# Gather-landing waits in the segment-max scan of a three-layer SAGE GNN kernel

A Trainium2 kernel in raw Bass, reviewed for correctness before it was run.

## The reference

~~~python
import numpy as np
import jax
import jax.numpy as jnp
def _softmax(x, axis=-1):
    return jax.nn.softmax(x, axis=axis)
def _gelu(x):
    return jax.nn.gelu(x, approximate=True)
def _silu(x):
    return jax.nn.silu(x)
def _sigmoid(x):
    return jax.nn.sigmoid(x)
def _layernorm(x, axis=-1, eps=1e-05):
    m = jnp.mean(x, axis=axis, keepdims=True)
    v = jnp.var(x, axis=axis, keepdims=True)
    return (x - m) / jnp.sqrt(v + eps)
def _scatter_add(tgt, idx, src, axis=0):
    return tgt.at[idx].add(src)
def _segment_sum(src, seg, n):
    return jax.ops.segment_sum(src, seg, n)
kernel_name = 'mk_gnn_preln_d1_gnn_r16_14283c'
def setup_inputs(seed: int=0):
    np.random.seed(seed)
    _w = jnp.asarray
    def _rec_inputs():
        import jax
        import jax.numpy as jnp
        _gk = jax.random.key(seed)
        x = -0.000202 + 1 * jax.random.normal(jax.random.fold_in(_gk, 1), (6250, 128), jnp.float32)
        src = jax.random.randint(jax.random.fold_in(_gk, 2), (200000,), 0, 6250, jnp.int32)
        dst = jnp.minimum((6250 * jax.random.uniform(jax.random.fold_in(_gk, 3), (200000,)) ** 2.0).astype(jnp.int32), 99999)
        _o = jnp.argsort(dst, stable=True)
        src = src[_o]
        dst = dst[_o]
        return (x, src, dst)
    x, src, dst = _rec_inputs()
    def _L0_gnn_setup():
        import jax, jax.numpy as jnp
        import numpy as np
        N = 3125
        E = 50000
        DIN = 128
        H = 256
        DOUT = 128
        NEG_SLOPE = 0.01
        def _lin(key, din, dout):
            return jax.random.normal(key, (din, dout), jnp.float32) * (1.0 / np.sqrt(din))
        def _sage_conv(x, src, dst, Wl, bl, Wr):
            agg = jax.ops.segment_max(x[src], dst, num_segments=x.shape[0])
            agg = jnp.where(jnp.isfinite(agg), agg, 0.0)
            return agg @ Wl + bl + x @ Wr
        key = jax.random.key(seed)
        ks = jax.random.split(key, 10)
        return {'x': jax.random.normal(ks[0], (N, DIN), jnp.float32), 'edge_index': jax.random.randint(ks[1], (2, E), 0, N, dtype=jnp.int64), 'Wl1': _lin(ks[2], DIN, H), 'bl1': jnp.zeros((H,), jnp.float32), 'Wr1': _lin(ks[3], DIN, H), 'Wl2': _lin(ks[4], H, H), 'bl2': jnp.zeros((H,), jnp.float32), 'Wr2': _lin(ks[5], H, H), 'Wl3': _lin(ks[6], H, DOUT), 'bl3': jnp.zeros((DOUT,), jnp.float32), 'Wr3': _lin(ks[7], H, DOUT)}
    _L0_gnn_all = _L0_gnn_setup()
    _L0_gnn_in = {k: v for k, v in _L0_gnn_all.items() if k in ('Wl1', 'bl1', 'Wr1', 'Wl2', 'bl2', 'Wr2', 'Wl3', 'bl3', 'Wr3')}
    del _L0_gnn_all
    return {'x': x, 'src': src, 'dst': dst, 'L0_gnn_Wl1': _L0_gnn_in['Wl1'], 'L0_gnn_bl1': _L0_gnn_in['bl1'], 'L0_gnn_Wr1': _L0_gnn_in['Wr1'], 'L0_gnn_Wl2': _L0_gnn_in['Wl2'], 'L0_gnn_bl2': _L0_gnn_in['bl2'], 'L0_gnn_Wr2': _L0_gnn_in['Wr2'], 'L0_gnn_Wl3': _L0_gnn_in['Wl3'], 'L0_gnn_bl3': _L0_gnn_in['bl3'], 'L0_gnn_Wr3': _L0_gnn_in['Wr3']}
def reference(x, src, dst, L0_gnn_Wl1, L0_gnn_bl1, L0_gnn_Wr1, L0_gnn_Wl2, L0_gnn_bl2, L0_gnn_Wr2, L0_gnn_Wl3, L0_gnn_bl3, L0_gnn_Wr3):
    import jax
    import jax.numpy as jnp
    def _L0_gnn_ref(x, edge_index, Wl1, bl1, Wr1, Wl2, bl2, Wr2, Wl3, bl3, Wr3):
        import jax, jax.numpy as jnp
        import numpy as np
        N = 3125
        E = 50000
        DIN = 128
        H = 256
        DOUT = 128
        NEG_SLOPE = 0.01
        def _lin(key, din, dout):
            return jax.random.normal(key, (din, dout), jnp.float32) * (1.0 / np.sqrt(din))
        def _sage_conv(x, src, dst, Wl, bl, Wr):
            agg = jax.ops.segment_max(x[src], dst, num_segments=x.shape[0])
            agg = jnp.where(jnp.isfinite(agg), agg, 0.0)
            return agg @ Wl + bl + x @ Wr
        src, dst = (edge_index[0], edge_index[1])
        h = jax.nn.leaky_relu(_sage_conv(x, src, dst, Wl1, bl1, Wr1), NEG_SLOPE)
        h = jax.nn.leaky_relu(_sage_conv(h, src, dst, Wl2, bl2, Wr2), NEG_SLOPE)
        h = jax.nn.leaky_relu(_sage_conv(h, src, dst, Wl3, bl3, Wr3), NEG_SLOPE)
        return h
    edge_index = jnp.stack([src, dst])
    h = jnp.maximum(_layernorm(x, axis=-1), 0.0)
    x = x + _L0_gnn_ref(h, edge_index, L0_gnn_Wl1, L0_gnn_bl1, L0_gnn_Wr1, L0_gnn_Wl2, L0_gnn_bl2, L0_gnn_Wr2, L0_gnn_Wl3, L0_gnn_bl3, L0_gnn_Wr3)
    return x
_drawn_inputs = setup_inputs
def setup_inputs(seed=0):
    import zlib
    import numpy as np
    out = dict(_drawn_inputs(seed))
    spreads = {'L0_gnn_bl1': (0.0, 0.27), 'L0_gnn_bl2': (0.0, 0.1), 'L0_gnn_bl3': (0.0, 0.285)}
    factors = {}
    for name, (base, spread) in spreads.items():
        noise = np.random.default_rng([zlib.crc32(name.encode()), seed]).standard_normal(out[name].shape)
        drawn = base * np.exp(spread * noise) if base else spread * noise
        out[name] = jnp.asarray(drawn.astype(out[name].dtype))
    for name, factor in factors.items():
        out[name] = (out[name] * factor).astype(out[name].dtype)
    return out
~~~

## The kernel before

This version failed with a semaphore race:

~~~text
SemaphoreRace: DVE (I-2790) waits for semaphore $122 landed0 >= 3520, which can be met by Pool (I-566) (incremented it to 3472), Pool (I-569) (incremented it to 3488), Pool (I-572) (incremented it to 3504), Pool (I-575) (incremented it to 3520) and also by Pool (I-578) (incremented it to 3536), Pool (I-581) (incremented it to 3552), Pool (I-584) (incremented it to 3568), Pool (I-587) (incremented it to 3584): on hardware the wait may pass after either.
~~~

Parts that the change does not touch are left out, as marked.

~~~python
from contextlib import ExitStack
import concourse.bass as bass
from concourse import mybir
ALU = mybir.AluOpType
ACT = mybir.ActivationFunctionType
AXIS = mybir.AxisListType
F32 = mybir.dt.float32
BF16 = mybir.dt.bfloat16
I32 = mybir.dt.int32
U32 = mybir.dt.uint32
P = 128
BLOCKS = 7
BLOCK_COLS = 8
RING_COLS = BLOCKS * BLOCK_COLS
CHAINS = 4
RUNS = CHAINS * P
BANK = 512
GROUPS = RING_COLS // CHAINS
BLOCK_GROUPS = BLOCK_COLS // CHAINS
TURNS = 2 * GROUPS + 1
TAIL_TILES = 10
STORES = 5
ACT_TILES = 8
DMA = 16
LOWEST = -3.4028234663852886e38
TOP_EXPONENT = 0x7F000000
SLOPE = 0.01
EPS = 1e-5
NO_NODE = 1 << 20
TILE_MASK = 0x7FFFFF80
def gnn_program(nc, x, src, dst, weights, out):
    NODES, F_IN = x.shape
    RUN = src.shape[1]
    COLS = CHAINS * RUN
    TILES = NODES // P
    STEPS = -(-COLS // RING_COLS)
    LAST = COLS - (STEPS - 1) * RING_COLS
    TAIL_STEPS = TILES // TAIL_TILES
    PAIRS = TILES // 2
# ... lines 40 to 42 left out
    F_MAX = max(max(s) for s in shapes)
    KC_MAX = F_MAX // P
    NO_EDGES = P * COLS
    PATCHED = NO_EDGES + 1
    LOG_ROWS = PATCHED + RUNS
    SIGNED = STEPS * BLOCKS + 1
    assert TILES % 2 == 0 and PAIRS % STORES == 0 and (BLOCKS - 1) * BLOCK_COLS < LAST
    assert LAST % CHAINS == 0 and KC_MAX * RUNS <= 2 * BANK and CHAINS * F_MAX <= 2 * BANK
    def width(b, last):
        return max(0, min(BLOCK_COLS, LAST - b * BLOCK_COLS)) if last else BLOCK_COLS
    def used_blocks(last):
        return [b for b in range(BLOCKS) if width(b, last)]
    LANDED = [DMA * ((STEPS - 1) * BLOCK_COLS + width(b, True)) for b in range(BLOCKS)]
    LOGGED = [DMA * (STEPS - 1 + (width(b, True) > 0)) for b in range(BLOCKS)]
    tables = [nc.dram_tensor(f"features_{l}", (NODES, s[0]), F32).ap() for l, s in enumerate(shapes)]
    widths = sorted({s[0] for s in shapes})
    logs = {w: nc.dram_tensor(f"running_max_log_{w}", (LOG_ROWS, w), F32).ap() for w in widths}
    with ExitStack() as ctx:
        def sb(name, shape, dt=F32):
            return ctx.enter_context(nc.sbuf_tensor(name, shape, dt))
        def ps(name, shape, dt=F32):
            return ctx.enter_context(nc.psum_tensor(name, shape, dt))
        def sem(name):
            return ctx.enter_context(nc.semaphore(name))
# ... lines 67 to 81 left out
        PICK = CHAINS * 2 * P
# ... lines 83 to 86 left out
        not_below = sb("not_below", [P, CHAINS, 2 * P], BF16)
        stage = sb("stage", [P, BLOCKS, BLOCK_COLS], I32)
        end_row = sb("end_row", [P, TILES], I32)
        wl_sb, wr_sb, b_sb = [], [], []
# ... lines 91 to 156 left out
        gathers_open = sem("gathers_open")
        landed = [sem(f"landed{b}") for b in range(BLOCKS)]
        turn = sem("turn")
        block_scanned, restart_staged = sem("block_scanned"), sem("restart_staged")
# ... lines 161 to 180 left out
        BINS = NODES + 1
        SLOTS = BINS + P
        next_row = nc.dram_tensor("sort_next_row", (SLOTS, 1), F32).ap()
        sorted_src = nc.dram_tensor("sorted_src", (P * COLS, 1), I32).ap()
        sorted_dst = nc.dram_tensor("sorted_dst", (P * COLS, 1), I32).ap()
# ... lines 186 to 200 left out
        LAYERS = len(shapes)
        LOADS = 2 + 2 * CHAINS
        CONSTS = 15 + 2 * CHAINS
        PREP = 20 + 2 * CHAINS
        ENDS = 11
        N_WEIGHTS = 3 * LAYERS * DMA
        PER_OUT = PAIRS // STORES * DMA
        def log_block(l, step, b, columns):
            w = shapes[l][0]
            body = logs[w][0:P * COLS, :].rearrange("(p c) f -> p (c f)", p=P)
            return body[:, bass.ds((step * BLOCKS + b) * (BLOCK_COLS * w), columns * w)]
        def run_neighbours(runs):
            pairs = []
            for h in range(CHAINS):
                p0 = 0 if h else 1
                pairs.append((prev_last[p0:P, h:h + 1], runs[h * P + p0 - 1:h * P + P - 1, RUN - 1:RUN]))
                p1 = P - 1 if h == CHAINS - 1 else P
                pairs.append((next_first[0:p1, h:h + 1], runs[h * P + 1:h * P + p1 + 1, 0:1]))
            return pairs
        block = ctx.enter_context(nc.Block())
        @block.gpsimd
        def _(pool):
# ... lines 223 to 225 left out
            def sort_group(g, place):
                n = g + COLS if place else g
                pool.wait_ge(sort_free, n + 1)
                flat = dst.rearrange("r j -> (r j)")
# ... lines 230 to 278 left out
            for l, (w, _n) in enumerate(shapes):
                if l == 0:
                    pool.wait_ge(h0_stored, DMA * TAIL_STEPS)
                else:
                    for b in range(STORES):
                        pool.wait_ge(h_stored[b], PER_OUT * l)
                def gather(i, first, last):
                    for b in used_blocks(last):
                        pool.wait_ge(block_scanned, i * BLOCKS + (SIGNED * l + b + 1))
                        if not first:
                            pool.wait_ge(logged[b], i * DMA + LOGGED[b] * l)
                        pool.sem_inc(gathers_open, 1)
                        for u in range(width(b, last)):
                            c = b * BLOCK_COLS + u
                            pool.indirect_dma_start(
                                ring[:, c * w:(c + 1) * w], None, tables[l],
                                bass.IndirectOffsetOnAxis(
                                    ap=stage[:, b, u:u + 1].bitcast(U32), axis=0),
                            ).then_inc(landed[b], DMA)
                if l == 0:
                    gather(0, True, False)
                with pool.Fori(1 if l == 0 else 0, STEPS - 1) as i:
                    gather(i, False, False)
                gather(STEPS - 1, False, True)
# ... lines 303 to 320 left out
        def _(dve):
# ... lines 322 to 325 left out
            if COLS < STEPS * RING_COLS:
                dve.memset(edges[:, :, COLS:STEPS * RING_COLS], 0).then_inc(const_done, 1)
            else:
                dve.sem_inc(const_done, 1)
            dve.memset(incoming[:, :, :], LOWEST).then_inc(const_done, 1)
# ... lines 331 to 364 left out
                for k in range(own_share.start, own_share.stop):
                    dve.tensor_scalar(h0_all[:, k, :], x_all[:, k, :], rstd[:, k:k + 1], shift[:, k:k + 1],
                                      ALU.mult, ALU.add).then_inc(h0_scaled, 1)
                dve.wait_ge(h0_scaled, (TAIL_TILES - ACT_TILES) * (s + 1))
                dve.tensor_scalar(h0_all[:, own_share, :], h0_all[:, own_share, :], 0.0, None,
                                  ALU.max).then_inc(h0_rest_done, 1)
            for s in range(TAIL_STEPS):
                statistics(s)
                if s:
                    normalise(s - 1)
            normalise(TAIL_STEPS - 1)
            dve.wait_ge(edges_loaded, LOADS * DMA)
            scratch_runs = restart.rearrange("p (h j) -> p h j", h=CHAINS)
            dve.tensor_tensor(scratch_runs[:, :, 1:RUN], dst_runs[:, :, 1:RUN], dst_runs[:, :, 0:RUN - 1],
                              ALU.is_lt).then_inc(order_checked, 1)
            dve.tensor_tensor(scratch_runs[:, :, 0], dst_runs[:, :, 0], prev_last[:, :],
                              ALU.is_lt).then_inc(order_checked, 1)
            dve.wait_ge(order_checked, 2)
            dve.tensor_reduce(disorder[:, :], restart[:, :], AXIS.X, ALU.add).then_inc(order_checked, 1)
            def sort_group(g, place):
                n = g + COLS if place else g
                done = 5
                for k in range(3):
                    dve.wait_ge(sort_loaded[k], n * DMA + DMA)
                dve.tensor_scalar(s_key_row, s_dst_row, float(NODES), None, ALU.min).then_inc(sort_v, 1)
                dve.tensor_scalar(s_f[:, 0:1], s_int[:, 0:1], float(NODES), None, ALU.min).then_inc(sort_v, 1)
                dve.wait_ge(sort_v, n * done + 2)
                dve.tensor_copy(s_int[:, 2:3], s_f[:, 0:1]).then_inc(sort_keyed, 1)
                dve.tensor_scalar(s_equal, s_key_row, s_f[:, 0:1], None, ALU.is_equal).then_inc(sort_v, 1)
                dve.wait_ge(sort_v, n * done + 3)
                dve.scalar_tensor_tensor(out=s_prior, in0=lane[:, 0:P], scalar=part[:, 0:1], in1=s_equal,
                                         op0=ALU.is_lt, op1=ALU.mult).then_inc(sort_v, 1)
                dve.tensor_reduce(s_f[:, 3:4], s_equal, AXIS.X, ALU.add).then_inc(sort_v, 1)
                dve.wait_ge(sort_v, n * done + 5)
                dve.tensor_reduce(s_f[:, 2:3], s_prior, AXIS.X, ALU.add).then_inc(sort_w, 1)
                dve.wait_ge(sort_w, n * 4 + 1)
                dve.wait_ge(sort_fetched, n * DMA + DMA)
                dve.tensor_tensor(s_f[:, 4:5], s_f[:, 1:2], s_f[:, 3:4], ALU.add).then_inc(sort_w, 1)
                dve.tensor_tensor(s_int[:, 4:5], s_f[:, 1:2], s_f[:, 2:3], ALU.add).then_inc(sort_w, 1)
                dve.scalar_tensor_tensor(out=s_f[:, 5:6], in0=s_f[:, 2:3], scalar=1.0, in1=s_f[:, 3:4],
                                         op0=ALU.add, op1=ALU.is_equal).then_inc(sort_w, 1)
                dve.wait_ge(sort_w, n * 4 + 4)
                dve.tensor_scalar(s_f[:, 6:7], part[:, 0:1], float(BINS), None, ALU.add).then_inc(sort_x, 1)
                dve.wait_ge(sort_x, n * 3 + 1)
                dve.tensor_tensor(s_f[:, 7:8], s_f[:, 0:1], s_f[:, 6:7], ALU.subtract).then_inc(sort_x, 1)
                dve.wait_ge(sort_x, n * 3 + 2)
                dve.tensor_tensor(s_f[:, 7:8], s_f[:, 7:8], s_f[:, 5:6], ALU.mult).then_inc(sort_x, 1)
                dve.wait_ge(sort_x, n * 3 + 3)
                dve.tensor_tensor(s_int[:, 3:4], s_f[:, 7:8], s_f[:, 6:7], ALU.add).then_inc(sort_placed, 1)
                dve.wait_ge(sort_put[0], n * DMA + DMA)
                if place:
                    dve.wait_ge(sort_put[1], g * DMA + DMA)
                    dve.wait_ge(sort_put[2], g * DMA + DMA)
                dve.sem_inc(sort_free, 1)
            dve.wait_ge(order_summed, 1)
            dve.tensor_copy(unsorted[:, :], back_ps[:, 0:1]).then_inc(unsorted_known, 1)
            dve.wait_ge(unsorted_known, 1)
            with dve.If(dve.value_load(unsorted[0:1, 0:1], min_val=0, max_val=1 << 24)):
                dve.wait_ge(h0_stored, DMA * TAIL_STEPS)
                dve.memset(bin_counts, 0.0).then_inc(sort_bins, 1)
                dve.wait_ge(sort_done, DMA)
                dve.sem_inc(sort_free, 1)
                with dve.Fori(0, COLS) as g:
                    sort_group(g, False)
                dve.wait_ge(sort_done, 2 * DMA)
                dve.memset(bin_starts[:, 0:1], 0.0).then_inc(sort_bins, 1)
                dve.tensor_tensor_scan(bin_starts[:, 1:SLOTS], bin_counts[:, 0:SLOTS - 1],
                                       bin_counts[:, 0:SLOTS - 1], 0.0, ALU.add, ALU.max
                                       ).then_inc(sort_bins, 1)
                dve.wait_ge(sort_done, 3 * DMA)
                with dve.Fori(0, COLS) as g:
                    sort_group(g, True)
                dve.wait_ge(sort_done, DMA * (3 + LOADS))
            dve.tensor_copy(src_turns, src_runs.rearrange("p (h j) -> p h j", h=CHAINS)).then_inc(prep_done, 1)
            dve.wait_ge(prep_done, 1)
            dve.tensor_copy(stage[:, 0:BLOCKS - 1, :],
                            src_t[:, 0:(BLOCKS - 1) * BLOCK_COLS].rearrange("p (b u) -> p b u", u=BLOCK_COLS)
                            ).then_inc(block_scanned, BLOCKS - 1)
            scratch = restart[:, :].bitcast(I32)
            scratch_ints = scratch.rearrange("p (h j) -> p h j", h=CHAINS)
            dve.tensor_scalar(scratch, dst_t, P - 1, None, ALU.bitwise_and).then_inc(prep_done, 1)
            dve.tensor_copy(run_start[:, :], dst_runs[:, :, 0]).then_inc(prep_done, 1)
            dve.tensor_copy(bounds[:, 0, :], dst_runs[:, :, 0]).then_inc(prep_done, 1)
            dve.tensor_copy(bounds[:, 1, :], next_first[:, :]).then_inc(prep_done, 1)
            dve.wait_ge(prep_done, 5)
            dve.tensor_copy(dst_low[:, :, 0:RUN], scratch_ints).then_inc(prep_done, 1)
            dve.tensor_copy(dst_low[:, :, RUN + 2], scratch_ints[:, :, 0]).then_inc(prep_done, 1)
            dve.memset(bounds[0:1, 0, 0:1], -1.0).then_inc(prep_done, 1)
            dve.tensor_tensor(joins[:, :], dst_runs[:, :, 0], prev_last[:, :], ALU.is_equal).then_inc(prep_done, 1)
            dve.wait_ge(prep_done, 9)
            dve.tensor_scalar(scratch, dst_t, TILE_MASK, None, ALU.bitwise_and).then_inc(prep_done, 1)
            for e in range(2):
                dve.scalar_tensor_tensor(
                    out=pick_bounds[:, e, :].rearrange("p (i h) -> p i h", h=CHAINS),
                    in0=lane[:, 0:PAIRS].unsqueeze(2).to_broadcast([P, PAIRS, CHAINS]), scalar=-2.0 * P,
                    in1=bounds[:, e, :].unsqueeze(1).to_broadcast([P, PAIRS, CHAINS]),
                    op0=ALU.mult, op1=ALU.add).then_inc(prep_done, 1)
            dve.wait_ge(prep_done, 12)
            dve.tensor_copy(dst_high[:, :, 0:RUN], scratch_ints).then_inc(prep_done, 1)
            dve.tensor_copy(dst_high[:, :, RUN + 2], scratch_ints[:, :, 0]).then_inc(prep_done, 1)
            dve.wait_ge(prep_done, 14)
            for h in range(CHAINS):
                dve.tensor_scalar(scratch_runs[:, h, :], dst_runs[:, h, :], run_start[:, h:h + 1], None,
                                  ALU.is_equal).then_inc(prep_done, 1)
            dve.wait_ge(prep_done, 14 + CHAINS)
            dve.tensor_reduce(lead[:, :], scratch_runs, AXIS.X, ALU.add).then_inc(prep_done, 1)
            dve.wait_ge(prep_done, 15 + CHAINS)
            for h in range(CHAINS):
                dve.tensor_scalar(lead_row[:, h:h + 1], lead[:, h:h + 1], float(CHAINS), float(h - CHAINS),
                                  ALU.mult, ALU.add).then_inc(prep_done, 1)
            dve.scalar_tensor_tensor(out=passes[:, :], in0=lead[:, :], scalar=float(RUN),
                                     in1=joins[:, :], op0=ALU.is_equal, op1=ALU.mult).then_inc(prep_done, 1)
            dve.tensor_tensor(restart_turns[:, :, 1:RUN], dst_runs[:, :, 1:RUN], dst_runs[:, :, 0:RUN - 1],
                              ALU.not_equal).then_inc(prep_done, 1)
            dve.wait_ge(prep_done, 17 + 2 * CHAINS)
            dve.tensor_scalar(patch_row[:, :], lead_row[:, :], part[:, 1:2], None, ALU.add).then_inc(prep_done, 1)
            dve.tensor_scalar(restart_turns[:, :, 1:RUN], restart_turns[:, :, 1:RUN], LOWEST, None,
                              ALU.mult).then_inc(prep_done, 1)
            dve.memset(restart_turns[:, :, 0], LOWEST).then_inc(prep_done, 1)
            dve.wait_ge(prep_done, PREP)
            dve.tensor_copy(restart_ps, restart[:, 0:RING_COLS]).then_inc(restart_staged, 1)
            for h in range(CHAINS):
                dve.tensor_scalar(diag[:, 0, h, :], ident[:, :], joins[:, h:h + 1], None,
                                  ALU.mult).then_inc(join_diag, 1)
                dve.tensor_scalar(diag[:, 1, h, :], ident[:, :], passes[:, h:h + 1], None,
                                  ALU.mult).then_inc(join_diag, 1)
            dve.wait_ge(join_spread, 1)
            dve.tensor_scalar(join_row[:, :, :].rearrange("p a b -> p (a b)"), carry_ps[:, 0:2 * RUNS],
                              -LOWEST, LOWEST, ALU.mult, ALU.add).then_inc(join_diag, 1)
            for l, (w, n) in enumerate(shapes):
                kc = w // P
                def group(g):
                    at = g % GROUPS * CHAINS * w
                    return ring[:, at:at + CHAINS * w]
                across = [P, CHAINS, 2 * P]
                def pick_slot(i):
                    return picks[:, bass.ds(i * PICK, PICK)].rearrange("p (h v) -> p h v", h=CHAINS)
                def pick_from(i):
                    dve.tensor_tensor(pick_slot(i), lane[:, :].unsqueeze(1).to_broadcast(across),
                                      pick_bounds[:, 0, bass.ds(i * CHAINS, CHAINS)].unsqueeze(2).to_broadcast(across),
                                      ALU.is_ge).then_inc(pick_lower, 1)
                def pick_not_below(i):
                    dve.wait_ge(pick_ready, i + 1)
                    dve.tensor_tensor(not_below[:, :, :], lane[:, :].unsqueeze(1).to_broadcast(across),
                                      pick_bounds[:, 1, bass.ds(i * CHAINS, CHAINS)].unsqueeze(2).to_broadcast(across),
                                      ALU.is_ge).then_inc(pick_upper, 1)
                def pick_below(i):
                    dve.wait_ge(pick_lower, i + 1)
                    dve.wait_ge(pick_upper, i + 1)
                    dve.tensor_tensor(pick_slot(i), pick_slot(i), not_below[:, :, :],
                                      ALU.subtract).then_inc(pick_ready, 1)
                def stage_block(i, b, ahead):
                    dve.tensor_copy(stage[:, b, :],
                                    src_t[:, bass.ds((i + ahead) * RING_COLS + b * BLOCK_COLS, BLOCK_COLS)]
                                    ).then_inc(block_scanned, 1)
                def scan_step(i, last, picking):
                    groups = LAST // CHAINS if last else GROUPS
                    for g in range(groups):
                        b, k = divmod(g, BLOCK_GROUPS)
                        carried = TURNS if g == 0 else 0
                        dve.wait_ge(turn, carried + 2 * g)
                        dve.tensor_tensor(
                            sum_ps[:, 0:CHAINS * w].rearrange("p (h f) -> p h f", h=CHAINS),
                            group(g - 1).rearrange("p (h f) -> p h f", h=CHAINS),
                            restart_ps[:, g * CHAINS:(g + 1) * CHAINS].unsqueeze(2).to_broadcast([P, CHAINS, w]),
                            ALU.add).then_inc(turn, 1)
                        if g == groups - 1:
                            dve.wait_ge(turn, 2 * g + 1)
                            nxt = 0 if last else (i + 1) * RING_COLS
                            dve.tensor_copy(restart_ps, restart_all[:, bass.ds(nxt, RING_COLS)]).then_inc(turn, 1)
                        columns = CHAINS * (k + 1) if last else width(b, last)
                        if last or k == 0:
                            dve.wait_ge(landed[b], i * (DMA * BLOCK_COLS) + (LANDED[b] * l + DMA * columns))
                        dve.wait_ge(turn, carried + 2 * g + 1)
                        dve.tensor_tensor(group(g), sum_ps[:, 0:CHAINS * w], group(g), ALU.max).then_inc(turn, 1)
                        if k == 0:
                            dve.wait_ge(turn, carried + 2 * g + 1)
                            if b == 0:
                                dve.sem_inc(turn, -TURNS)
                                stage_block(i, BLOCKS - 1, 0)
                            elif last:
                                stage_block(0, b - 1, 0)
                            else:
                                stage_block(i, b - 1, 1)
                        elif picking and b == 1:
                            pick_from(i)
                        elif picking and b == 2:
                            pick_not_below(i)
                        elif picking and b == 3:
                            pick_below(i)
                    if last:
                        dve.wait_ge(turn, 2 * groups + 1)
                        dve.sem_inc(turn, -(2 * groups + 1))
                        dve.sem_inc(block_scanned, 1)
                def end_rows():
                    dve.wait_ge(below_counted, TILES + 2)
                    dve.wait_ge(run_kept, TILES)
                    of_run, of_chain, first = run_id[:, :, 0], run_id[:, :, 1], run_id[:, :, 2]
                    dve.tensor_tensor(own_edges[:, :], upto[:, :], below[:, :], ALU.subtract).then_inc(ends_step, 1)
                    dve.scalar_tensor_tensor(out=in_run[:, :], in0=of_run, scalar=float(COLS), in1=of_chain,
                                             op0=ALU.mult, op1=ALU.add).then_inc(ends_step, 1)
                    dve.scalar_tensor_tensor(out=in_patch[:, :], in0=of_run, scalar=float(CHAINS), in1=of_chain,
                                             op0=ALU.mult, op1=ALU.add).then_inc(ends_step, 1)
                    dve.tensor_tensor(leads_run[:, :], first, node[:, 0, :], ALU.is_equal).then_inc(ends_step, 1)
                    dve.wait_ge(ends_step, 4)
                    dve.scalar_tensor_tensor(out=in_run[:, :], in0=upto[:, :], scalar=CHAINS / 2, in1=in_run[:, :],
                                             op0=ALU.mult, op1=ALU.add).then_inc(ends_step, 1)
                    dve.wait_ge(ends_step, 5)
                    dve.tensor_scalar(in_run[:, :], in_run[:, :], float(COLS // 2 - CHAINS - NO_EDGES), None,
                                      ALU.add).then_inc(ends_step, 1)
                    dve.wait_ge(ends_step, 6)
                    dve.scalar_tensor_tensor(out=in_patch[:, :], in0=in_patch[:, :], scalar=float(PATCHED - NO_EDGES),
                                             in1=in_run[:, :], op0=ALU.add, op1=ALU.subtract).then_inc(ends_step, 1)
                    dve.wait_ge(ends_step, 7)
                    dve.tensor_tensor(in_patch[:, :], in_patch[:, :], leads_run[:, :], ALU.mult).then_inc(ends_step, 1)
                    dve.wait_ge(ends_step, 8)
                    dve.tensor_tensor(in_run[:, :], in_run[:, :], in_patch[:, :], ALU.add).then_inc(ends_step, 1)
                    dve.wait_ge(ends_step, 9)
                    dve.scalar_tensor_tensor(out=in_run[:, :], in0=own_edges[:, :], scalar=0.0,
                                             in1=in_run[:, :], op0=ALU.is_gt, op1=ALU.mult).then_inc(ends_step, 1)
                    dve.wait_ge(ends_step, 10)
                    dve.tensor_scalar(end_row[:, 0:TILES], in_run[:, :], float(NO_EDGES), None,
                                      ALU.add).then_inc(ends_step, 1)
                dve.wait_ge(const_done, CONSTS)
                if l == 0:
                    dve.sem_inc(pick_ready, 1)
                    dve.wait_ge(restart_staged, 1)
                    dve.wait_ge(h0_stored, DMA * TAIL_STEPS)
                dve.memset(group(GROUPS - 1), 0.0).then_inc(turn, TURNS)
                if l == 0:
                    with dve.Fori(0, PAIRS) as i:
                        scan_step(i, False, True)
                    with dve.Fori(PAIRS, STEPS - 1) as i:
                        scan_step(i, False, False)
                    end_rows()
                else:
                    with dve.Fori(0, STEPS - 1) as i:
                        scan_step(i, False, False)
                scan_step(STEPS - 1, True, False)
                dve.wait_ge(carry_turned, l + 1)
                dve.wait_ge(join_diag, 2 * CHAINS + 1)
                for c in range(kc):
                    dve.tensor_tensor_scan(carry_scan[:, c, :], join_row[:, 1, :],
                                           carry_ps[:, c * RUNS:(c + 1) * RUNS], 0.0,
                                           ALU.add, ALU.max).then_inc(join_step, 1)
                for c in range(kc):
                    before = sum(s[0] for s in shapes[:l]) // P
                    dve.wait_ge(join_step, before + c + 1)
                    dve.tensor_tensor(incoming[:, c, 1:RUNS], carry_scan[:, c, 0:RUNS - 1],
                                      join_row[:, 0, 1:RUNS], ALU.add).then_inc(incoming_ready, 1)
                dve.wait_ge(incoming_turned, l + 1)
                dve.wait_ge(patch_landed, DMA * CHAINS * (l + 1))
                dve.tensor_tensor(patch[:, 0:CHAINS * w], patch[:, 0:CHAINS * w], back_ps[:, 0:CHAINS * w],
                                  ALU.max).then_inc(patched, 1)
                def mask(q):
                    b = q % 3
                    dve.wait_ge(agg_turned, PAIRS * l + q + 1)
                    dve.tensor_scalar(finite[b][:, 0:2 * w], turn_ps[b][:, 0:2 * w].bitcast(I32),
                                      TOP_EXPONENT, TOP_EXPONENT, ALU.bitwise_and, ALU.bitwise_xor
                                      ).then_inc(mask_done, 1)
                def guard(q):
                    b = q % 3
                    dve.wait_ge(mask_done, PAIRS * l + q + 1)
                    dve.wait_ge(agg_zeroed, PAIRS * l + 3 + max(0, q - 2))
                    dve.sem_inc(guard_open, 1)
                    dve.copy_predicated(agg[b][:, 0:2 * w], finite[b][:, 0:2 * w], turn_ps[b][:, 0:2 * w]
                                        ).then_inc(agg_done, 1)
                def add_own(q):
                    b = q % 3
                    dve.wait_ge(z_ready, PAIRS * l + q + 1)
                    dve.tensor_tensor(z_sum[b][:, 0:2 * n], mm_ps[b][:, 0:2 * n],
                                      own[:, q * 2 * n:(q + 1) * 2 * n], ALU.add).then_inc(sum_done, 1)
                def leaky(q):
                    b = q % 3
                    kept = PER_OUT * l + DMA * (q // STORES)
                    dve.wait_ge(sum_done, PAIRS * l + q + 1)
                    if l < LAYERS - 1:
                        if kept:
                            dve.wait_ge(h_stored[q % STORES], kept)
                        dve.scalar_tensor_tensor(out=h_out[q % STORES][:, 0:2 * n], in0=z_sum[b][:, 0:2 * n],
                                                 scalar=SLOPE, in1=z_sum[b][:, 0:2 * n],
                                                 op0=ALU.mult, op1=ALU.max).then_inc(h_done, 1)
                    else:
                        dve.scalar_tensor_tensor(out=mm_ps[b][:, 0:2 * n], in0=z_sum[b][:, 0:2 * n],
                                                 scalar=SLOPE, in1=z_sum[b][:, 0:2 * n],
                                                 op0=ALU.mult, op1=ALU.max).then_inc(leaked, 1)
                def residual(q):
                    b = q % 3
                    dve.wait_ge(leaked, q + 1)
                    dve.wait_ge(h_stored[q % STORES], PER_OUT * l + DMA * (q // STORES))
                    dve.tensor_tensor(h_out[q % STORES][:, 0:2 * n], mm_ps[b][:, 0:2 * n],
                                      own[:, TILES * n + q * 2 * n:TILES * n + (q + 1) * 2 * n],
                                      ALU.add).then_inc(h_done, 1)
                dve.wait_ge(own_done, TILES * (l + 1))
                if l == LAYERS - 1:
                    dve.wait_ge(residual_loaded, DMA)
                for q in range(PAIRS + 2):
                    if q < PAIRS:
                        mask(q)
                    if q >= 2:
                        leaky(q - 2)
                    if q < PAIRS:
                        guard(q)
                    if 1 <= q <= PAIRS:
                        add_own(q - 1)
                    if q >= 2 and l == LAYERS - 1:
                        residual(q - 2)
        @block.tensor
        def _(pe):
            pe.sem_inc(below_counted, 2)
            pe.wait_ge(order_checked, 3)
            pe.matmul(back_ps[:, 0:1], ones[:, :], disorder[:, :], start=True, stop=True).then_inc(order_summed, 1)
            pe.wait_ge(join_diag, 2 * CHAINS)
            for f in range(2):
                for h in range(CHAINS):
                    mm = pe.matmul(carry_ps[:, (f * CHAINS + h) * P:(f * CHAINS + h + 1) * P], ones[:, :],
                                   diag[:, f, h, :], start=True, stop=True)
            mm.then_inc(join_spread, 1)
            pe.wait_ge(weights_loaded, N_WEIGHTS)
            pe.wait_ge(join_diag, 2 * CHAINS + 1)
            for l, (w, n) in enumerate(shapes):
                kc = w // P
                def own_turn(j, p):
                    pe.wait_ge(in_loaded[p], j * DMA + DMA * (PAIRS * l + 1))
                    for c in range(kc):
                        turn = pe.transpose(turn_ps[0][:, c * P:(c + 1) * P],
                                            h_in[p][:, c * P:(c + 1) * P], ident[:, :])
                    turn.then_inc(in_turned, 1)
                def own_project(j, p):
                    pe.wait_ge(in_copied, j * 2 + (TILES * l + p + 1))
                    for c in range(kc):
                        pe.matmul(mm_ps[p][:, 0:n], h_turned[p][:, c, :], wr_sb[l][:, c, :],
                                  start=(c == 0), stop=False)
                    pe.matmul(mm_ps[p][:, 0:n], ones[0:1, :], b_sb[l][:, :],
                              start=False, stop=True).then_inc(own_mm, 1)
                def own_pair(j):
                    for p in range(2):
                        own_turn(j, p)
                        own_project(j, p)
                def select_run(i, p):
                    pe.wait_ge(below_counted, i * 2 + (p + 1))
                    for h in range(CHAINS):
                        chosen = picks[:, bass.ds(i * PICK + (h * 2 + p) * P, P)]
# ... lines 708 to 763 left out
        def _(act):
# ... lines 765 to 781 left out
            for l, (w, n) in enumerate(shapes):
                if l == 0:
                    act.wait_ge(h0_stored, DMA * TAIL_STEPS)
                else:
                    for b in range(STORES):
                        act.wait_ge(h_stored[b], PER_OUT * l)
# ... lines 788 to 832 left out
        def _(sp):
# ... lines 834 to 858 left out
            for l, (w, n) in enumerate(shapes):
                def log_step(i, last):
                    for b in used_blocks(last):
                        c, columns = b * BLOCK_COLS, width(b, last)
                        sp.wait_ge(block_scanned, i * BLOCKS + (SIGNED * l + BLOCKS + b + 1))
                        sp.dma_start(log_block(l, i, b, columns), ring[:, c * w:(c + columns) * w]
                                     ).then_inc(logged[b], DMA)
                with sp.Fori(0, STEPS - 1) as i:
# ... lines 867 to 869 left out
                sp.dma_start(logs[w][PATCHED:LOG_ROWS, :].rearrange("(p h) f -> p (h f)", p=P),
                             patch[:, 0:CHAINS * w]).then_inc(patch_stored, DMA)
                made = tables[l + 1] if l < LAYERS - 1 else out
                for q in range(PAIRS):
                    sp.wait_ge(h_done, PAIRS * l + q + 1)
# ... lines 875 to 880 left out
def kernel(**inputs):
# ... lines 882 to 906 left out
    given = {
        name: nc.dram_tensor(name, a.shape, mybir.dt.from_np(a.dtype), kind="ExternalInput").ap()
        for name, a in arrays.items()
    }
    out = nc.dram_tensor("out", (rows, arrays["L0_gnn_Wl3"].shape[1]), F32, kind="ExternalOutput").ap()
# ... lines 912 to 916 left out
~~~

## The change

The kernel sorts edges into 512 runs and gathers source rows into a ring of seven blocks. VectorE scans the ring for running maxima, and SyncE logs each scanned block to DRAM. The change gives the final, shorter ring step the same landing rule as every other step: VectorE waits once, at the first group of a block, until all of that block's gathers have landed. The number of columns awaited is `width(b, last)`, so the shortened last block is counted correctly.

~~~diff
--- before.py
+++ after.py
@@ -531,11 +531,10 @@
                         if g == groups - 1:
                             dve.wait_ge(turn, 2 * g + 1)
                             nxt = 0 if last else (i + 1) * RING_COLS
                             dve.tensor_copy(restart_ps, restart_all[:, bass.ds(nxt, RING_COLS)]).then_inc(turn, 1)
-                        columns = CHAINS * (k + 1) if last else width(b, last)
-                        if last or k == 0:
-                            dve.wait_ge(landed[b], i * (DMA * BLOCK_COLS) + (LANDED[b] * l + DMA * columns))
+                        if k == 0:
+                            dve.wait_ge(landed[b], i * (DMA * BLOCK_COLS) + (LANDED[b] * l + DMA * width(b, last)))
                         dve.wait_ge(turn, carried + 2 * g + 1)
                         dve.tensor_tensor(group(g), sum_ps[:, 0:CHAINS * w], group(g), ALU.max).then_inc(turn, 1)
                         if k == 0:
                             dve.wait_ge(turn, carried + 2 * g + 1)
~~~

## The check

The check is the build for the chip, then a run in the instruction-level simulator with its race detector on. The run must end, and the outputs must be finite and agree with the reference within bounds. The ways it can end:

A. it passes
B. a data race: two accesses to the same memory (SBUF, PSUM or DRAM) that nothing orders, a PSUM bank conflict among them
C. a semaphore race: a wait that different increments can meet, or an increment or clear that is not ordered with a wait and can change what the wait sees
D. deadlock or hang: instructions wait on each other for ever, whether the build finds the cycle, the simulator stops, or the run times out
E. NaN or inf turns up in an output or on the way
F. wrong values: finite, but they differ from the reference by more than the check allows
G. a read of memory that was never written or still holds another tile's data, or an access out of bounds
H. the build refuses the kernel: no space, an operand or instruction that the hardware rules do not allow, or a check of the builder such as low-precision accumulation
I. the chip stops the program with an error

## The review, before the run

**Sizes.** 200000 edges over 512 runs give RUN = 391 and COLS = 1564. With RING_COLS = 56, STEPS = 28 and LAST = 52. In the last step blocks 0–5 are 8 columns wide and block 6 is 4. The earlier report agrees: 27·128 + 64 = 3520, and the block's full count is 3584.

**`landed[b]`.** Pool increments it by 16 per gather, with up to eight gathers in flight on one semaphore. The old last step waited for four of eight. The Trainium skill's "DMA: Bandwidth & Descriptors" says a count shared by DMAs in flight does not tell which bytes have arrived.
- The new wait is `i * (DMA * BLOCK_COLS) + (LANDED[b] * l + DMA * width(b, last))`.
- For layer 0 and i = 27 it is 3456 + 128 = 3584 for blocks 0–5, and 3456 + 64 = 3520 for block 6.
- Both equal `LANDED[b]`, so every gather must have finished. Layers 1 and 2 add whole multiples of `LANDED[b]`.
- Overshoot is excluded. The next gather on that block waits for `block_scanned` and `logged[b]`, and across layers for `h_stored`, all downstream of this scan.

**Coverage of k = 1.** The second group has no landing wait of its own, but the k = 0 wait on the same engine covers all eight columns. The last step has 13 groups, and block 6 has only g = 12, which is k = 0. Every block therefore has its wait. Steps 0–26 already used this rule and ran before the old report.

**Possible deadlock from the stronger wait.**
- gather(27, b) needs `block_scanned` ≥ 189 + b + 1. Step 26 ends at 195, which opens blocks 0–5.
- Block 6 needs 196, which `stage_block(27, 6, 0)` supplies at g = 0. That depends only on block 0 landing.
- The log of step 26, block 6 also needs 196. Logs of earlier blocks are released in step 26. There is no cycle.

**`stage` reuse.** `stage_block(0, b - 1, 0)` overwrites indices that block b-1's gathers read. VectorE has already waited for all of those gathers at block b-1, k = 0. Safe.

**`ring` reuse.** The log of block b in step 27 waits for 197 + b. For blocks 0–5 the stage copy at block b+1 supplies it, after `dve.wait_ge(turn, carried + 2 * g)` has seen the previous max finish; for block 6 the closing `dve.sem_inc(block_scanned, 1)` does, after the wait for `turn` ≥ 27. From layer 1 to layer 2, where `w` is the same, group 13, reset by the next layer's memset, was logged before gather(27, 6) could open, and that gather has landed; layer 1's memset writes `ring` columns past all of layer 0's groups. Safe.

**`turn`.** In the last step g = 12 takes it from 24 to 25 (add), 26 (restart copy) and 27 (max). The closing wait is 2·13 + 1 = 27 and the subtraction is 27, leaving 0. The next layer's memset adds 29, which matches `carried`. Safe.

**`logged[b]`.** Pool waits for `i * DMA + LOGGED[b] * l`, with `LOGGED` = 448 for 28 logs. One log per block is in flight at a time. Safe.

**Indices.** The last stage copy reads `src_t` columns 1560–1567. The padding memset from COLS to STEPS·RING_COLS covers the final four. The last log ends at column 1564, exactly COLS.

**Numerics.** Arithmetic is untouched. Adding `LOWEST` to ordinary feature values rounds to a finite number.

**Least trusted place.** At the end of the last step `dve.sem_inc(block_scanned, 1)` follows `stage_block(0, 5, 0)`, and nothing waits for that copy. The copy makes the count 202 in layer 0 and the plain increment makes it 203. SyncE's wait for block 5 is 202. If the plain increment could overtake the copy, either could satisfy that wait. The ring data would still be right, because the wait for `turn` ≥ 27 covers every max, so only an ordering complaint is possible. Next-layer block 5 needs 203, which requires both increments. Both come from one engine in program order, so they are probably treated as ordered, but this code lies after the point the old run reached. Parts of Pool, ScalarE, TensorE and SyncE are also not shown.

Chances: A 0.82, B 0.03, C 0.07, D 0.02, E 0.01, F 0.02, G 0.01, H 0.01, I 0.01.

Forecast: A

## The result

The version failed with a semaphore race.

~~~text
SemaphoreRace: SP (I-5927) waits for semaphore $130 block_scanned >= 202, which can be met by DVE (I-2862) (incremented it to 202) and also by DVE (I-2865) (incremented it to 203): on hardware the wait may pass after either.
~~~

## The repair

A later version passed the same check. Against the failing version:

~~~diff
--- before.py
+++ after.py
@@ -527,35 +527,35 @@
                             sum_ps[:, 0:CHAINS * w].rearrange("p (h f) -> p h f", h=CHAINS),
                             group(g - 1).rearrange("p (h f) -> p h f", h=CHAINS),
                             restart_ps[:, g * CHAINS:(g + 1) * CHAINS].unsqueeze(2).to_broadcast([P, CHAINS, w]),
                             ALU.add).then_inc(turn, 1)
                         if g == groups - 1:
                             dve.wait_ge(turn, 2 * g + 1)
                             nxt = 0 if last else (i + 1) * RING_COLS
                             dve.tensor_copy(restart_ps, restart_all[:, bass.ds(nxt, RING_COLS)]).then_inc(turn, 1)
                         if k == 0:
-                            dve.wait_ge(landed[b], i * (DMA * BLOCK_COLS) + (LANDED[b] * l + DMA * width(b, last)))
-                        dve.wait_ge(turn, carried + 2 * g + 1)
-                        dve.tensor_tensor(group(g), sum_ps[:, 0:CHAINS * w], group(g), ALU.max).then_inc(turn, 1)
-                        if k == 0:
                             dve.wait_ge(turn, carried + 2 * g + 1)
                             if b == 0:
-                                dve.sem_inc(turn, -TURNS)
                                 stage_block(i, BLOCKS - 1, 0)
                             elif last:
                                 stage_block(0, b - 1, 0)
                             else:
                                 stage_block(i, b - 1, 1)
-                        elif picking and b == 1:
+                            dve.wait_ge(landed[b], i * (DMA * BLOCK_COLS) + (LANDED[b] * l + DMA * width(b, last)))
+                        dve.wait_ge(turn, carried + 2 * g + 1)
+                        dve.tensor_tensor(group(g), sum_ps[:, 0:CHAINS * w], group(g), ALU.max).then_inc(turn, 1)
+                        if g == 0:
+                            dve.sem_inc(turn, -TURNS)
+                        if picking and k and b == 1:
                             pick_from(i)
-                        elif picking and b == 2:
+                        elif picking and k and b == 2:
                             pick_not_below(i)
-                        elif picking and b == 3:
+                        elif picking and k and b == 3:
                             pick_below(i)
                     if last:
                         dve.wait_ge(turn, 2 * groups + 1)
                         dve.sem_inc(turn, -(2 * groups + 1))
                         dve.sem_inc(block_scanned, 1)
                 def end_rows():
                     dve.wait_ge(below_counted, TILES + 2)
                     dve.wait_ge(run_kept, TILES)
                     of_run, of_chain, first = run_id[:, :, 0], run_id[:, :, 1], run_id[:, :, 2]
~~~

## Which parts matter

Each of these was run through the same check:

- only the part of the repair at lines 536 to 542 (from `dve.wait_ge(landed[b], i * (DMA * BLOCK_COLS) + (LANDED[b] * l + DMA *`) of the failing version: read memory that it had not written, or went out of bounds ("RuntimeError: Attempt to read data for sbuf tensor ring (id: 6) accessed memory that's partially uninitialized")
- only the part of the repair at lines 548 to 552 (from `elif picking and b == 1:`) of the failing version: deadlocked ("DeadlockException: Deadlock detected! / simulate(): machine quiescent with 6 timeline(s) still parked — deadlock: /   core 0 I-2484: parked on SemWait { wait: SyncWait { sync_type: semaphore, id: 129, ant_name: Some("turn"), wait_mode: sem_ge_imm, wait_value: Some(30), wait_reg: None }, receive_overhead_ns: 7 }")

## Why

**Counting `block_scanned`.** The preparation copy adds BLOCKS - 1 = 6. Each ring step then runs `stage_block` once per block, at k = 0, so each step adds 7. Through step 26 the count is 6 + 27·7 = 195.

In the last step of layer 0, blocks 0 to 6 take it from 196 to 202. The 202 comes from `stage_block(0, b - 1, 0)` at b = 6, which is g = 12. The closing `dve.sem_inc(block_scanned, 1)` makes 203.

SP's log wait is `i * BLOCKS + (SIGNED * l + BLOCKS + b + 1)`. With i = 27, l = 0 and b = 5 it is 189 + 7 + 6 = 202, the value in the message.

**Why two increments can meet it.** At g = 12 the failing code issues these on VectorE:

1. the max, which brings `turn` to 27;
2. a wait for `turn` ≥ 25;
3. the stage copy, which adds to `block_scanned` when it completes;
4. `dve.wait_ge(turn, 2 * groups + 1)`, a wait for 27;
5. the subtraction from `turn`;
6. `dve.sem_inc(block_scanned, 1)`.

Step 4 proves that the max is complete, but the copy comes after the max and adds nothing to `turn`. The bare increment can therefore land while the copy is still in flight, and either one may be the increment that makes 202. The distance from I-2862 to I-2865 fits steps 3 to 6.

**Where it comes from.** The change to the `landed` waits did not create this. The copy and the bare increment stand unchanged in the version before. That version's report names a wait earlier in VectorE's code, I-2790, so its run showed nothing about the end of the step. The `landed` report does not recur.

**What the repair does.** It makes the stage copy before the landing wait and the max, so the order at g = 12 becomes add, restart copy, stage copy, max. The closing wait for `turn` ≥ 27 needs the max. The max follows the stage copy in VectorE's in-order queue, so the copy has counted before the bare increment executes. The check accepts this order; no chip run is shown.

**The halves of the repair.** They are one move, cut and paste, and the runs show that neither stands alone.

- The first half alone removes the landing wait and the max without putting them back. The ring is then read before it is written. The message does not say which instruction read it.
- The second half alone keeps the old max and adds another. At g = 0, `turn` goes 29, 30, 31, and `dve.sem_inc(turn, -TURNS)` leaves 2. The added `dve.wait_ge(turn, carried + 2 * g + 1)` then wants 30, the value in the deadlock message. Every increment of `turn` shown is VectorE's own, and those still to come stand later in its code, behind this wait.

Placing `sem_inc(turn, -TURNS)` after the max is thus a consequence of the move: the wait for 30 must come before the subtraction. The added `k and` keeps the pick calls on k = 1, as the old `elif` did. It has nothing to do with the race.

**Not settled.** Neither half is enough, but no run shows whether a different, smaller change would do. One candidate, not run, keeps the old order and makes VectorE wait for `block_scanned` ≥ SIGNED * (l + 1) + BLOCKS - 2 just before the bare increment. That is 202 in layer 0.

## On a chip

By the code shown, the ambiguity is real but should not corrupt data: block 5's last max is complete before the stage copy is issued, and the next layer's gather of block 5 waits for 203, which needs both increments. The Trainium skill's "PSUM — Partial Sum Buffer" says a sequencer's increment can fire while an earlier engine instruction is still in flight, so the wait could pass after either. No chip run is shown.

## The review in hindsight

The review found the place and the exact values: the copy makes 202, the bare increment 203, SyncE waits for 202, and "nothing waits for that copy". It then discounted the point: "Both come from one engine in program order, so they are probably treated as ordered". That was assumed and not checked, and C received 0.07.

Two engine instructions pass through VectorE's strict FIFO queue in program order, though even that does not make the first one's output safe for the second to read without a wait. Here one increment comes from a copy on the datapath and the other from a bare `sem_inc` that the sequencer handles. The skill page on PSUM separates exactly these classes.

The code shows the same distinction two lines earlier. `dve.wait_ge(turn, 2 * groups + 1)` stands before VectorE subtracts from a semaphore that VectorE itself raised. That wait would be needless if program order were enough, and it covers the max but not the copy issued after it.

The review was right that the ring data would be correct. But "only an ordering complaint is possible" described a failure of a check that runs a race detector, and should have raised C above A.

## What to carry to other kernels

When a bare `sem_inc` follows an engine instruction that raises the same semaphore, and a wait can be met by either increment, find the wait or explicit drain between them that proves the engine instruction complete; program order on one engine does not. For a wait on another semaphore, trace the increment it needs: check that it belongs to that instruction, to one issued after it in the same in-order engine queue (a DMA queue does not complete in order), or to work that itself waited for that instruction. When a change cures one reported race, recount the semaphores in the code after the old stopping point, because the earlier report says nothing about that code. Harmless data does not clear a wait that two unordered increments can meet.
